# A change to a kernel

A Trainium2 kernel in raw Bass for eight cores. Each change is traced through the code before it is run; then its result is given, and at the end why.

## The inputs

From the reference program:

~~~python
kernel_name = 'mk_xattn_ffn_d2_seqx_r4_b39f3d'
~~~

The reference program's inputs, by name, type and shape, before any split over the cores:

~~~text
x: float32 [4, 512, 512]
ctx_2048: float32 [4, 512, 512]
L0_ffn_Wr: float32 [512, 8]
L0_ffn_br: float32 [8]
L0_ffn_W1: float32 [512, 2048]
L0_ffn_b1: float32 [2048]
L0_ffn_W2: float32 [2048, 512]
L0_ffn_b2: float32 [512]
L0_ffn_A1: float32 [8, 16, 512]
L0_ffn_B1: float32 [8, 2048, 16]
L0_ffn_A2: float32 [8, 16, 2048]
L0_ffn_B2: float32 [8, 512, 16]
L1_xattn_Wq: float32 [512, 512]
L1_xattn_bq: float32 [512]
L1_xattn_Wkv: float32 [512, 1024]
L1_xattn_bkv: float32 [1024]
L1_xattn_Wp: float32 [512, 512]
L1_xattn_bp: float32 [512]
L1_ffn_w1: float32 [2048, 512]
L1_ffn_g1: float32 [512]
L1_ffn_w2: float32 [512, 2048]
L1_ffn_g2: float32 [2048]
~~~

## The kernel

This version passes the check below. Parts that the changes do not touch are left out, as marked.

~~~python
from contextlib import ExitStack
import concourse.bass as bass
from concourse import mybir
F32 = mybir.dt.float32
F32R = mybir.dt.float32r
BF16 = mybir.dt.bfloat16
F16 = mybir.dt.float16
U16 = mybir.dt.uint16
I16 = mybir.dt.int16
U32 = mybir.dt.uint32
ALU = mybir.AluOpType
ACT = mybir.ActivationFunctionType
AX = mybir.AxisListType.X
P = 128
CORES = 8
T = 2048
TQ = T // CORES
QT = TQ // P
D = 512
F = 2048
NB = 4
KB = D // P
FB = F // P
TT = T // P
E = 8
R = 16
H = 16
HD = D // H
HG = P // HD
G = H // HG
RING = HG + 1
# ... lines 32 to 55 left out
def blocks(ap, b):
    return ap.rearrange("p (a b) -> p a b", b=b)
# ... lines 58 to 68 left out
def row(ap1, n):
    return ap1.rearrange("(o n) -> o n", o=1).to_broadcast([P, n])
# ... lines 71 to 79 left out
def build_front(nc, c, a, s):
    RF = 4
    CHUNKS = 2 * NB
    UV = KB * NB
# ... lines 84 to 90 left out
    LOOPED = (KB - 1) * NB
    with ExitStack() as ctx:
        m = Memory(nc, ctx)
        X, CTX = c["x"], c["ctx"]
        parts = Parts(c["sk"][:, :, :].rearrange("p r t -> p (r t)"))
        VT = parts.take(2, T)
        WA = parts.take(RA, F // 2)
        WVQ = parts.take(KB + 1, D)
        WV = WVQ[:, 1:KB + 1, :].rearrange("p g (q n) -> p g q n", n=P)
        WQ = WVQ[:, 0:KB, :]
        ZQ = parts.take(KB, TQ)
        qz = c["qz"][:, :, :, :, :].rearrange("p t g h q -> p (t g h q)")
        parts = Parts(qz)
        CWB, XQ, XQT = parts.take(NB, KB, P), parts.take(QT * D), parts.take(KB, TQ)
        BK, BQ = c["o"][:, 0, :], c["o"][:, 1, :]
        BIAS2, B2, Z = c["wp"][:, 0, :], c["wp"][:, 1, :], c["wp"][:, 2:2 + QT, :]
# ... lines 107 to 114 left out
        am = m.sb("f_am", [P, H])
        rq = m.sb("f_rq", [P, H])
# ... lines 117 to 136 left out
        DG = blocks(MIX[:, :], P)
# ... lines 138 to 149 left out
        dd = m.sb("f_cross_scale", [P, QT, NB, KB])
        VTB = m.sb("f_vT_steps", [P, 2, T], BF16)
# ... lines 152 to 154 left out
        SKA = m.sb("f_key_scales", [P, H, TT])
        with ExitStack() as early:
# ... lines 157 to 159 left out
            CWU = e.sb("f_cross_w_scaled", [P, NB, D])
# ... lines 161 to 163 left out
        ACC, PT2 = c["banks"][:, 0:QT, :], c["banks"][:, QT, :]
# ... lines 165 to 167 left out
        YB = ((PH[:, 0, :], PH[:, 1, :], ACC[:, 0, :], ACC[:, 1, :]), (PT2[:, :], KTR[:, :], PH[:, 0, :], PH[:, 1, :]))
        S = lambda k: m.sem("f_" + k)
        con_s = S("constants")
        first_in = [S("ctx_first_in_%d" % t) for t in range(NB)]
        ctx_in = {n: S("ctx_in_%d" % n) for n in range(1, NB)}
# ... lines 173 to 183 left out
        pv_s, vt_s, vtb_s, vtr_s, vi_s = (S("v_" + k) for k in ("product", "added", "steps", "transposed", "copied"))
# ... lines 185 to 193 left out
        of_pe = lambda step: (of_pe_s, ONCE_BY_PE.index(step) + 1)
        of_act = lambda step: (of_act_s, ONCE_BY_ACT.index(step) + 1)
# ... lines 196 to 198 left out
        t2r_s, ffn_s, z2p_s, zq_s, pq_s, qf_s, qi_s, qtr_s = (S(k) for k in (
            "t2_masked", "experts_ready", "z2_transposed", "z2T_ready", "q_product", "q_added", "q_steps", "q_transposed"))
        qz_s, v_s, p_s = S("q_zeroed"), S("vector_steps"), S("pool_steps")
        c["carry"] = {"wv3": WV[:, KB - 1, :, :], "bv3": c["bv3"], "product": pv_s, "added": vt_s,
                      "pq": pq_s, "qf": qf_s, "qi": qi_s, "bq": BQ}
        SMALL = ((WRS, WR), (A1S, A1))
        raw = lambda f: RAW[:, f % RF, :]
        W1B = lambda f: blocks(raw(f)[:, 0:KB * P], P)
# ... lines 207 to 209 left out
        W1L = lambda f: blocks(LOW[:, f % RF, 0:KB * P], P)
        W2L = lambda f: LOW[:, f % RF, (KB + 1) * P:(KB + 1) * P + D]
        PIECES = [(g, n) for g in range(KB) for n in range(NB)]
# ... lines 213 to 230 left out
        def own_in(eng):
            for t in range(NB):
# ... lines 233 to 235 left out
        with nc.Block() as block:
            @block.sync
            def _(sp):
                def load_ctx(n):
                    sp.dma_start(CTX[:, NB * n:NB * (n + 1), :, :].rearrange("p t k n -> p (t k n)"), a["ctxT"][n]).then_inc(ctx_in[n], 16)
# ... lines 241 to 244 left out
                def load_half(n):
                    if n >= RA:
                        sp.wait_ge(wabs_s, n - RA + 1)
                    if n < CHUNKS:
                        of = a["w1T"][n // 2 * P:(n // 2 + 1) * P, n % 2 * (F // 2):(n % 2 + 1) * (F // 2)]
                        sp.dma_start(WA[:, n % RA, :], of).then_inc(wabs_in[n % RA], 16)
                    else:
                        of = a["w2T"][(n - CHUNKS) * 2 * P:(n - CHUNKS + 1) * 2 * P, :]
                        sp.dma_start(blocks(WA[:, n % RA, :], D), of.rearrange("(f p) n -> p f n", p=P)).then_inc(wabs_in[n % RA], 16)
                def load_wv(g):
                    sp.dma_start(WVQ[:, 1 + g, :], a["Wv"][g]).then_inc(wv_in[g], 16)
                for t in range(NB):
# ... lines 257 to 261 left out
                sp.dma_start(blocks(WR[:, :], E), a["Wr"].rearrange("(k p) e -> p k e", p=P)).then_inc(wr_in, 16)
                sp.dma_start(blocks(A1[:, :], P), a["A1T"].rearrange("(k p) e -> p k e", p=P)).then_inc(a1_in, 16)
# ... lines 264 to 266 left out
                sp.dma_start(BR[:, :], row(a["br"], E)).then_inc(br_in, 16)
                sp.dma_start(WKR[:, :, :], a["Wkv"][:, 0:D].rearrange("(k p) n -> p k n", p=P)).then_inc(wk_in, 16)
                sp.dma_start(BK[:, :], row(a["bk"], D)).then_inc(bk_in, 16)
# ... lines 270 to 275 left out
                sp.dma_start(BIAS2[:, :], row(a["b2"], D)).then_inc(b2_in, 16)
# ... lines 277 to 280 left out
                sp.dma_start(BQ[:, :], row(a["bq"], D)).then_inc(q_in, 16)
                for n in range(RA, EARLY_ABS + RA):
                    load_half(n)
                for f in range(FB):
# ... lines 285 to 289 left out
                    if f == 8:
                        sp.wait_ge(pv_s, LOOPED)
                        sp.dma_start(WQ, a["Wq"].rearrange("(k p) n -> p k n", p=P)).then_inc(q_in, 16)
                sp.wait_ge(*of_act("key_scales_copied"))
                for n in range(2):
                    sp.dma_start(s["skT"].rearrange("h (t n) -> (h t) n", n=P)[n * P:(n + 1) * P, :], SKT[:, n, :]).then_inc(sk_out, 16)
                sp.wait_ge(sk_out, 32)
                for head in range(HG):
                    if head == 0:
                        sp.wait_ge(vtb_s, KB - 1)
                    if head == 2:
                        sp.wait_ge(wabs_s, 2 * CHUNKS)
                    if head == 3:
                        sp.wait_ge(pq_s, QT)
                    sp.dma_start(c["sk"][:, head, :], row(s["skT"][head], T)).then_inc(c["sk_in"][head], 16)
# ... lines 305 to 353 left out
            def _(act):
                def high(to, of):
                    return act.copy(to.bitcast(F32R), of)
# ... lines 357 to 366 left out
                def high_ctx(t):
                    if t < NB:
                        act.wait_ge(first_in[t], 16)
                    else:
                        act.wait_ge(ctx_in[t // NB], 16)
# ... lines 372 to 385 left out
                def v_copied(i):
                    g, h = i // 2, i % 2
                    act.wait_ge(vtr_s, i + 1)
                    act.copy(c["v"][:, 8 * h:8 * h + 8, g * P:(g + 1) * P], blocks(KTR[:, :].bitcast(BF16), P)).then_inc(vi_s, 1)
                def k_copied(t):
                    act.wait_ge(ktr_s, t + 1)
                    act.copy(c["kT"][:, :, t * P:(t + 1) * P], blocks(KTR[:, 0:256].bitcast(BF16), P)).then_inc(kt_s, 1)
# ... lines 393 to 396 left out
                for b in range(NB):
# ... lines 398 to 405 left out
                act.copy(XQT, blocks(KTR[:, :].bitcast(BF16), TQ)).then_inc(of_act_s, 1)
# ... lines 407 to 412 left out
                act.wait_ge(wr_s, NB)
# ... lines 414 to 419 left out
                for j in range(QT):
                    act.wait_ge(zp_s, j + 1)
                    high(ZTS[:, 0, :, j * P:(j + 1) * P], blocks(ACC[:, j, :], P)).then_inc(zh_s, 1)
# ... lines 423 to 468 left out
                act.copy(SKT[:, :, :], blocks(KTR[:, 0:2 * P], P)).then_inc(of_act_s, 1)
                v_added(LOOPED)
                for j in range(QT):
                    act.wait_ge(z2p_s, j + 1)
                    act.copy(ZQ[:, :, j * P:(j + 1) * P], blocks(PH[:, j, :], P)).then_inc(zq_s, 1)
# ... lines 474 to 476 left out
                for j in range(2):
                    here = slice(HD * j, HD * (j + 1))
                    act.copy(c["qz"][here, 0, :, j, :], blocks(PH[here, 0, 0:256].bitcast(BF16), P))
            @block.vector
            def _(dve):
# ... lines 482 to 499 left out
                def v_steps(g):
                    vt, sv = VT[:, g % 2, :], c["sv"][:, g:g + 1]
                    dve.wait_ge(vt_s, NB * (g + 1))
# ... lines 503 to 506 left out
                    if g >= 2:
                        dve.wait_ge(vtr_s, 2 * (g - 1))
                    dve.tensor_scalar(VTB[:, g % 2, :], vt, ROUND, None, ALU.subtract).then_inc(vtb_s, 1)
                def head_steps(product, b, scales, scale, added, scales_ready=None):
                    heads = blocks(QK[:, :], HD)
# ... lines 512 to 520 left out
                    st.then(dve.tensor_tensor(blocks(KR[:, :], HD), heads, bcast(rq[:, :], HD), ALU.mult))
# ... lines 522 to 531 left out
                for t in range(NB):
# ... lines 533 to 547 left out
                zb = blocks(zz, P)
# ... lines 549 to 554 left out
                for j in range(QT):
                    st.did(dve.tensor_tensor(dd[:, j, :, :], blocks(dw[:, :], KB), dx[:, KB * j:KB * (j + 1)].unsqueeze(1).to_broadcast([P, NB, KB]), ALU.mult))
                for b in range(NB):
# ... lines 558 to 561 left out
                for j in range(QT):
                    for k in range(KB):
# ... lines 564 to 567 left out
                        for b in range(NB):
                            here = X[:, j, b * P:(b + 1) * P]
                            last = dve.scalar_tensor_tensor(here, YB[j][k][:, b * P:(b + 1) * P], dd[:, j, b, k:k + 1], here, ALU.mult, ALU.add)
                            if b < NB - 1:
# ... lines 572 to 580 left out
                for j in range(QT):
                    dve.wait_ge(zh_s, j + 1)
                    here = slice(j * P, (j + 1) * P)
                    minus(dve, ZTS[:, 1, :, here], blocks(ACC[:, j, :], P), ZTS[:, 0, :, here]).then_inc(zl_s, 1)
# ... lines 585 to 589 left out
                st.then(dve.tensor_tensor(lg[:, :, :], blocks(PT2[:, 0:QT * E], E), BR[:, :].unsqueeze(1).to_broadcast([P, QT, E]), ALU.add))
# ... lines 591 to 613 left out
                st.did(dve.tensor_copy(MT[:, :, :].rearrange("p k t -> p (k t)"), ACC[:, 1, 0:TQ].bitcast(BF16)))
# ... lines 615 to 624 left out
                for f in range(FB):
# ... lines 626 to 644 left out
                    if f == MEANS_AT:
                        dve.wait_ge(*of_pe("ffn_w_totals"))
                        st.then(dve.tensor_reduce(wt[:, :], blocks(KTR[:, 0:2 * CHUNKS], CHUNKS), AX, ALU.add))
# ... lines 648 to 661 left out
                for j in range(QT):
                    dve.wait_ge(ffn_s, j + 1)
                    st.then(dve.scalar_tensor_tensor(X[:, j, :], ACC[:, j, :], top[:, j, 0:1], X[:, j, :], ALU.mult, ALU.add))
# ... lines 665 to 669 left out
                dve.wait_ge(pq_s, 1)
                head_steps(ACC[:, 0, :], BQ, c["sq"][:, 0, :], float(HD) ** -0.5, (qf_s, 1))
# ... lines 672 to 674 left out
                for j in range(2, HG):
                    here = slice(HD * j, HD * (j + 1))
                    dve.tensor_copy(c["qz"][here, 0, :, j, :], blocks(PH[here, 0, 0:256].bitcast(BF16), P))
            @block.tensor
            def _(pe):
# ... lines 680 to 684 left out
                both = lambda of: (of(0), of(1))
# ... lines 686 to 699 left out
                def v_part(i, q):
# ... lines 701 to 708 left out
                    step = pe.matmul(kp(("v", i)), WV[:, g, q, :], CTX[:, NB * n:NB * (n + 1), q, :], start=(q == 0), stop=(q == KB - 1))
                    if q == KB - 1:
                        step.then_inc(pv_s, 1)
# ... lines 712 to 714 left out
                def v_transpose(i):
# ... lines 716 to 720 left out
                    last.then_inc(vtr_s, 1)
# ... lines 722 to 748 left out
                def down(f):
# ... lines 750 to 755 left out
                    for j in range(QT):
                        last = product(ACC[:, j, :], both(lambda h: MIXS[:, f % 2, h, j * P:(j + 1) * P]), (W2H[:, f % 2, :], W2L(f)), f == 0, False)
# ... lines 758 to 763 left out
                pe.wait_ge(aw_s, NB)
# ... lines 765 to 768 left out
                    v_product(i)
                pe.wait_ge(xq_s, 1)
                for k in range(KB):
                    for j in range(QT):
                        at = (k * QT + j) * (P // 2)
                        last = pe.transpose(KTR[:, at:at + P // 2].bitcast(BF16), XQ[:, j * D + k * P:j * D + (k + 1) * P], c["identb"][:, :])
                last.then_inc(of_pe_s, 1)
                pe.wait_ge(*of_act("xqT_ready"))
                pe.wait_ge(wr_s, NB)
                pe.wait_ge(rw_s, 1)
                for j in range(QT):
                    for k in range(KB):
                        if j == 1 and k >= 2:
                            pe.wait_ge(ya_s, k - 1)
                        pe.matmul(YB[j][k], XQT[:, k, j * P:(j + 1) * P], CWB[:, :, k, :], start=True, stop=True).then_inc(y_s, 1)
                v_product(3)
                v_product(4)
                for j in range(QT):
                    pe.wait_ge(z_s, QT + j + 1)
                    z_transpose(ACC[:, j, :], j, zp_s)
                v_product(5)
                pe.wait_ge(sl0_s, 1)
                pe.wait_ge(zl_s, QT)
                for k in range(KB):
                    last = product(PT2[0:E, 0:TQ], both(lambda h: WRS[:, h, k * E:(k + 1) * E]), zT(k), k == 0, k == KB - 1)
                last.then_inc(of_pe_s, 1)
                w1(0)
                pe.wait_ge(*of_act("logitsT_copied"))
                for j in range(QT):
                    last = pe.transpose(PT2[:, j * E:(j + 1) * E], LGT[:, j * P:(j + 1) * P], c["ident"][0:E, 0:E])
                last.then_inc(of_pe_s, 1)
                pe.wait_ge(sl0_s, 2)
                for k in range(KB):
                    last = product(KTR[:, 0:TQ], both(lambda h: A1S[:, h, k, :]), zT(k), k == 0, k == KB - 1)
                last.then_inc(of_pe_s, 1)
                v_product(6)
                pe.wait_ge(mk_s, 2 * QT)
                for k in range(2):
                    for j in range(QT):
                        at = (k * QT + j) * (P // 2)
                        last = pe.transpose(ACC[:, 1, at:at + P // 2].bitcast(BF16), MK[:, k, j, :], c["identb"][:, :])
                last.then_inc(of_pe_s, 1)
                pe.wait_ge(mk_s, 3 * QT)
                for j in range(QT):
                    last = pe.matmul(PT2[:, j * P:(j + 1) * P], c["ones"][:, :], DG[:, j, :], start=True, stop=True)
                last.then_inc(of_pe_s, 1)
                k_product(0)
                for f in range(FB):
                    adapter(f, 0)
                    if f + 1 < FB:
                        w1(f + 1)
                    if f == MEANS_AT:
                        pe.wait_ge(wabs_s, 2 * CHUNKS)
                        turn(("w", 0))
                        pe.matmul(KTR[:, 0:2 * CHUNKS], c["ones"][:, :], c["wabs"][:, :, :].rearrange("p w k -> p (w k)"),
                                  start=True, stop=True).then_inc(of_pe_s, 1)
                    if f in V_TURN_AT:
                        v_transpose(2 * V_TURN_AT[f])
                    if loop_piece(f) is not None:
                        v_product(loop_piece(f))
                    if f + 1 < TT:
                        k_product(f + 1)
                    if f in V_TURN_AT:
                        v_transpose(2 * V_TURN_AT[f] + 1)
                    if f == FB - 1:
                        v_part(LOOPED, 0)
                    pe.wait_ge(g_s, f * 2 + 1)
                    adapter(f, 1)
                    if f >= 1:
                        down(f - 1)
                    k_transpose(f)
                v_part(LOOPED, 1)
                pe.wait_ge(sk_s, 1)
                turn(("s", 0))
                for n in range(2):
                    last = pe.transpose(KTR[:, n * P:(n + 1) * P], SKA[:, n * (H // 2):(n + 1) * (H // 2), :].rearrange("p h t -> p (h t)"), c["ident"][:, :])
                last.then_inc(of_pe_s, 1)
                down(FB - 1)
                v_part(LOOPED, 2)
                pe.wait_ge(t2r_s, 1)
# ... lines 849 to 872 stand in the diff
    ON_DVE = (1, 4, 7)
    ON_ACT = tuple(u for u in range(U) if u not in ON_DVE)
    LAST_ON_ACT = (0, 2)
    NW = G * QT
    SLOTS = 3
    STEP = float(2 ** 24)
    with ExitStack() as ctx:
        m = Memory(nc, ctx)
        K, V, Q, O = c["kT"], c["v"], c["qz"], c["o"]
        SK, sk_in = c["sk"], c["sk_in"]
        S = m.sb("d_scores", [P, HG, T])
        PI = m.sb("d_steps", [P, HG, T], U16)
        PT = m.sb("d_stepsT", [P, U, HALF], U16)
        mx = m.sb("d_max", [P, NW, HG, 2])
        ms = m.sb("d_minus_largest", [P, NW, HG])
        nb = m.sb("d_bias", [P, NW, HG])
        nsq = m.sb("d_minus_sq", [P, QT, H])
        rs = m.sb("d_sum", [P, 2, HG])
        rr = m.sb("d_rsum", [P, 2, HG])
        WM = m.sb("d_w", [P, 2, F])
        WI = m.sb("d_w_rounded", [P, F // 4], I16)
        PS = m.ps("d_ps", [P, 2, HALF])
        PP = c["banks"]
        CTX, VT3 = c["ctx"], c["vt3"]
        QK = c["o"][:, 0, :]
        KR, KI = c["wp"][:, 0, 0:D // 2].bitcast(I16), c["wp"][:, 0, D // 2:D].bitcast(BF16)
        VTB = c["wp"][:, 1:3, :].rearrange("p k n -> p (k n)").bitcast(BF16)
        am = m.sb("d_am", [P, H])
        rq = m.sb("d_rq", [P, H])
        av = m.sb("d_av", [P, 1])
        rv = m.sb("d_rv", [P, 1])
        carry = c["carry"]
        WV3, pv_s, vt_s, pq_s, qf_s, qi_s = (carry[n] for n in ("wv3", "product", "added", "pq", "qf", "qi"))
        V_DONE = KB * NB
        TURN_AT = {3: 0, 4: 1}
        VALUES_AT = (7, 9, 11, 13)
        TWICE = 20
        qtr_s, qz_s, vs_s, vb_s, vtr_s, vi_s = (m.sem("d_" + n) for n in (
            "q_transposed", "q_copied", "value_scale", "value_steps", "values_transposed", "values_copied"))
        PO = m.ps("d_po", [P, 2, HG, HD])
        wp_in, q_s, wi_s = m.sem("d_wp_in"), m.sem("d_pool_steps"), m.sem("d_w_steps")
        wm_in = [m.sem("d_w_in_%d" % n) for n in range(2)]
        sc_s, mx_s, nsq_s, nb_s, exp_s = (m.sem("d_" + k) for k in ("scores_ready", "scaled", "minus_sq", "bias_ready", "exp_done"))
        pt_s = m.sem("d_products")
        tr_s, eva_s, evd_s, o_s, v_s = (m.sem("d_" + k) for k in (
            "transposed", "copied_by_scalar", "copied_by_vector", "o_ready", "vector_steps"))
        def on_act(w):
            return ON_ACT if w + 1 < NW else LAST_ON_ACT
        def on_dve(w):
            return tuple(u for u in range(U) if u not in on_act(w))
        with nc.Block() as block:
            @block.sync
            def _(sp):
# ... lines 926 to 962 stand in the diff
                    pool.wait_ge(wm_in[n % 2], 16 * (n // 2 + 1))
                    here = slice(i * (F // 4), (i + 1) * (F // 4))
                    scale = c["iw"][:, 0:1] if n < NB else c["si"][:, 4 * (n - NB) + i:4 * (n - NB) + i + 1]
                    to = c["w1i"][:, n, here] if n < NB else c["w2i"][:, 4 * (n - NB) + i, :]
# ... lines 967 to 978 stand in the diff
                    for j in range(HG):
                        head = HG * (w // QT) + j
                        at = w * HG + j
                        pool.wait_ge(mx_s, w * U + 2 * j + 2)
                        q.then(pool.tensor_scalar(ms[:, w, j:j + 1], mx[:, w, j, 0:1], mx[:, w, j, 1:2], nsq[:, w % QT, head:head + 1], ALU.max, ALU.mult))
                        pool.tensor_scalar(nb[:, w, j:j + 1], ms[:, w, j:j + 1], LN255, None, ALU.add).then_inc(nb_s, 1)
                        if 1 <= at <= TWICE:
                            ternary((at - 1) // HG, (at - 1) % HG)
                        if at >= TWICE:
                            ternary(w, j)
                        if at in VALUES_AT:
                            value_steps(VALUES_AT.index(at))
                        if w == NW - 1:
                            pool.wait_ge(wp_in, 16)
                            q.did(pool.tensor_scalar(c["wp"][:, j, :], c["wp"][:, j, :], c["sv"][:, j:j + 1], STEP, ALU.mult, ALU.mult))
            @block.scalar
            def _(act):
                def copy_out(w, u):
                    act.wait_ge(tr_s, w * U + u + 1)
                    if w >= 1:
                        act.wait_ge(pt_s, (w - 1) * U + u + 1)
                    act.copy(PT[:, u, :].bitcast(U32), PP[:, u % SLOTS, :].bitcast(U32)).then_inc(eva_s, 1)
                def exp(w, j):
                    act.wait_ge(nb_s, w * HG + j + 1)
                    if w >= 1:
                        act.wait_ge(tr_s, w * U - U + 2 * j + 2)
                    act.activation(PI[:, j, :], S[:, j, :], ACT.Exp, bias=nb[:, w, j:j + 1],
                                   scale=c["sq"][:, w % QT, HG * (w // QT) + j:HG * (w // QT) + j + 1],
                                   accum_out=rs[:, w % 2, j:j + 1]).then_inc(exp_s, 1)
                def value_added(n):
                    act.wait_ge(pv_s, V_DONE - NB + n + 1)
                    act.activation(VT3[:, n * D:(n + 1) * D], PP[:, n - 2 if n == 2 else 2, :], ACT.Identity, bias=c["bv3"][:, KB - 1:KB]).then_inc(vt_s, 1)
                def values_copied(h):
                    act.wait_ge(vtr_s, h + 1)
                    act.copy(V[:, 8 * h:8 * h + 8, (KB - 1) * P:KB * P], blocks(PP[:, 2, :].bitcast(BF16), P)).then_inc(vi_s, 1)
                def queries_copied():
                    act.wait_ge(qtr_s, 1)
                    for j in range(HG):
                        here = slice(HD * j, HD * (j + 1))
                        act.copy(Q[here, 1, :, j, :], blocks(PP[here, 1, 0:256].bitcast(BF16), P)).then_inc(qz_s, 1)
                for w in range(NW):
                    for j in range(HG):
                        exp(w, j)
                        before = w - 1 if j == 0 else w
                        for u in on_act(before):
                            if (u // 2 + 1) % HG == j and before >= 0:
# ... lines 1025 to 1032 stand in the diff
                for u in on_act(NW - 1):
                    if u // 2 == HG - 1:
                        copy_out(NW - 1, u)
                act.preload_act_table(ACT.Square)
            @block.vector
            def _(dve):
                st = Steps(dve, v_s)
                def maxima(w, u):
                    j, h = u // 2, u % 2
                    head = HG * (w // QT) + j
                    if h == 0:
                        dve.wait_ge(sk_in[head % RING], 16 * (head // RING + 1))
                    dve.wait_ge(sc_s, w * U + u + 1)
                    if h == 0 and w >= 1:
                        dve.wait_ge(exp_s, (w - 1) * HG + j + 1)
                    dve.tensor_tensor_reduce(S[:, j, h * HALF:(h + 1) * HALF], PS[:, u % 2, :],
                                             SK[:, head % RING, h * HALF:(h + 1) * HALF], 1.0, -3.0e38,
                                             ALU.mult, ALU.max, mx[:, w, j, h:h + 1]).then_inc(mx_s, 1)
                def scale_tile(w, between):
                    for u in range(U):
                        maxima(w, u)
                        between(u)
                    between(U)
                def inverse_sums(w):
                    dve.wait_ge(exp_s, w * HG + HG)
                    st.did(dve.reciprocal(rr[:, w % 2, :], rs[:, w % 2, :]))
                def output(w):
                    st.settle()
                    dve.wait_ge(pt_s, w * U + U)
                    dve.tensor_tensor(blocks(O[:, w % QT, w // QT * P:(w // QT + 1) * P], HD), PO[:, w % 2, :, :],
                                      bcast(rr[:, w % 2, :], HD), ALU.mult).then_inc(o_s, 1)
                def copy_out(w, u):
                    dve.wait_ge(tr_s, w * U + u + 1)
                    if w >= 1:
                        dve.wait_ge(pt_s, (w - 1) * U + u + 1)
                    dve.tensor_copy(PT[:, u, :].bitcast(U32), PP[:, u % SLOTS, :].bitcast(U32)).then_inc(evd_s, 1)
                def minus_scales(t):
                    dve.tensor_scalar(nsq[:, t, :], c["sq"][:, t, :], -1.0, None, ALU.mult).then_inc(nsq_s, 1)
                def second_queries(u):
                    heads = blocks(QK, HD)
                    if u == 1:
                        dve.wait_ge(pq_s, QT)
                        dve.tensor_tensor(QK, PP[:, 1, :], carry["bq"], ALU.add).then_inc(qf_s, 1)
                    if u == 2:
                        dve.wait_ge(qf_s, QT)
                        st.did(dve.tensor_reduce(am[:, :], heads, AX, ALU.max, apply_absolute_value=True))
                    if u == 3:
                        st.settle()
                        st.then(dve.tensor_scalar(c["sq"][:, 1, :], am[:, :], float(HD) ** -0.5 / QMAX, 1e-8, ALU.mult, ALU.max))
                        st.did(dve.reciprocal(rq[:, :], c["sq"][:, 1, :]))
                        minus_scales(1)
                        st.settle()
                        st.then(dve.tensor_scalar(rq[:, :], rq[:, :], float(HD) ** -0.5, None, ALU.mult))
                        st.did(dve.tensor_tensor(blocks(KR, HD), heads, bcast(rq[:, :], HD), ALU.mult))
                    if u == 4:
                        st.settle()
                        dve.tensor_copy(KI, KR).then_inc(qi_s, 1)
                def value_scale():
                    sv = c["sv"][:, KB - 1:KB]
                    dve.wait_ge(vt_s, V_DONE)
                    st.then(dve.tensor_reduce(av[:, :], VT3[:, :], AX, ALU.max, apply_absolute_value=True))
                    st.then(dve.tensor_scalar(sv, av[:, :], 1.0 / QMAX, 1e-8, ALU.mult, ALU.max))
                    dve.reciprocal(rv[:, :], sv).then_inc(vs_s, 1)
                minus_scales(0)
                scale_tile(0, second_queries)
                for w in range(NW):
                    def between(u):
                        if u == 2 and w >= 1:
                            output(w - 1)
                        if u == 4 and w == 0:
                            value_scale()
                        if u == U:
                            inverse_sums(w)
                        for v in on_dve(w):
                            if u == v + 2 or (u == U and v + 2 > U):
                                copy_out(w, v)
                    if w + 1 < NW:
                        scale_tile(w + 1, between)
                    else:
                        for u in range(U + 1):
                            between(u)
                        output(w)
            @block.tensor
            def _(pe):
                def scores(w, u):
                    j, h = u // 2, u % 2
                    if w * U + u >= 2:
                        pe.wait_ge(mx_s, w * U + u - 1)
                    for q in range(2):
                        at = h * HALF + q * 512
                        last = pe.matmul(PS[:, h, q * 512:(q + 1) * 512], Q[:, w % QT, w // QT, j, :], K[:, w // QT, at:at + 512],
                                         start=True, stop=True)
                    last.then_inc(sc_s, 1)
                def copied(w, u):
                    if u in on_act(w):
                        pe.wait_ge(eva_s, w * len(ON_ACT) + on_act(w).index(u) + 1)
                    else:
                        pe.wait_ge(evd_s, w * len(ON_DVE) + on_dve(w).index(u) + 1)
                def transposes(w, u):
                    j, h = u // 2, u % 2
                    if h == 0:
                        pe.wait_ge(exp_s, w * HG + j + 1)
                    if w == 0 and u == 0:
                        pe.wait_ge(vt_s, V_DONE - 1)
                    if w == 0 and u == 1:
                        pe.wait_ge(qz_s, HG)
                    if w == 0 and u == 2:
                        pe.wait_ge(vt_s, V_DONE)
                    if u == 2 and w - 1 in TURN_AT:
                        pe.wait_ge(vi_s, TURN_AT[w - 1] + 1)
                    if u >= SLOTS:
                        copied(w, u - SLOTS)
                    elif w >= 1:
                        copied(w - 1, max(v for v in range(U) if v % SLOTS == u))
                    for t in range(8):
                        at = h * HALF + t * P
                        last = pe.transpose(PP[:, u % SLOTS, t * 64:(t + 1) * 64].bitcast(BF16), PI[:, j, at:at + P].bitcast(BF16), c["identb"][:, :])
                    last.then_inc(tr_s, 1)
                def products(w, u):
                    j, h = u // 2, u % 2
                    copied(w, u)
                    if u == 0 and w == NW - QT:
                        pe.wait_ge(vi_s, 2)
                    if u == 0 and w >= 1:
                        pe.wait_ge(o_s, w)
                    for t in range(8):
                        at = HG * (w // QT) + j
                        last = pe.matmul(PO[:, w % 2, j, :], PT[:, u, t * P:(t + 1) * P].bitcast(F16), V[:, 8 * h + t, HD * at:HD * (at + 1)],
                                         start=(h == 0 and t == 0), stop=(h == 1 and t == 7))
                    last.then_inc(pt_s, 1)
                def value_part(i):
                    n, k = 2 + i // KB, i % KB
                    step = pe.matmul(PP[:, 0 if n == 2 else 2, :], WV3[:, k, :], CTX[:, NB * n:NB * (n + 1), k, :], start=(k == 0), stop=(k == KB - 1))
                    if k == KB - 1:
                        step.then_inc(pv_s, 1)
                def queries_transposed():
                    pe.wait_ge(qi_s, QT)
                    for g in range(G):
                        last = pe.transpose(PP[:, 1, g * 64:(g + 1) * 64].bitcast(BF16), KI[:, g * P:(g + 1) * P], c["identb"][:, :])
                    last.then_inc(qtr_s, 1)
                def values_transposed(w, h):
                    copied(w, 5)
                    pe.wait_ge(vb_s, 2 * h + 2)
                    for t in range(8):
                        last = pe.transpose(PP[:, 2, t * 64:(t + 1) * 64].bitcast(BF16), VTB[:, (8 * h + t) * P:(8 * h + t + 1) * P], c["identb"][:, :])
                    last.then_inc(vtr_s, 1)
# ... lines 1179 to 1187 stand in the diff
                    scores(1, u)
                for w in range(NW):
                    for j in range(HG):
                        transposes(w, 2 * j)
                        transposes(w, 2 * j + 1)
                        for h in range(2):
                            ahead = w * U + U + 2 * j + 2 + h
                            if ahead < NW * U:
                                scores(ahead // U, ahead % U)
                            if j >= 1:
                                products(w, 2 * j - 2 + h)
                            elif w >= 1:
                                products(w - 1, U - 2 + h)
                    if w in TURN_AT:
                        values_transposed(w, TURN_AT[w])
                for h in range(2):
                    products(NW - 1, U - 2 + h)
def build_output_and_bitlinear(nc, c, a, out):
    with ExitStack() as ctx:
        m = Memory(nc, ctx)
        WP, W1I, W2I = c["wp"], c["w1i"], c["w2i"]
        BP, G1, G2 = c["bp"], c["g1"], c["g2"]
        OA, X = c["o"], c["x"]
        XI = m.sb("e_x_steps", [P, QT, D], BF16)
        OT = m.sb("e_oT", [P, QT, KB, P])
        XU = m.sb("e_centred", [P, D])
        stats = m.sb("e_stats", [P, 6])
        mv = m.sb("e_mv", [P, 2])
        ve = m.sb("e_ve", [P, 2])
        rp = m.sb("e_power", [P, 2])
        am = m.sb("e_am", [P, 4])
        mm = m.sb("e_clipped", [P, 2])
        rm = m.sb("e_inverse", [P, 2])
        sc = m.sb("e_scale", [P, 2])
        sh = m.sb("e_hidden_factor", [P, 1])
        ss = m.sb("e_ssq", [P, 1])
        af = m.sb("e_alpha_over_f", [P, 2])
        al = m.sb("e_alpha", [P, QT, 4])
        XIT = m.sb("e_x_stepsT", [P, KB, P], BF16)
        HU = m.sb("e_relu", [P, F])
        HR = m.sb("e_h", [P, F])
        HG = m.sb("e_hg", [P, F])
        SQ = m.sb("e_squares", [P, F])
        YI = m.sb("e_h_steps", [P, F], U16)
        YIT = m.sb("e_h_stepsT", [P, QT, FB, P], BF16)
        Y = m.sb("e_y", [P, QT, D])
        PH = m.ps("e_ph", [P, F])
        PX, PTR = c["banks"][:, 0, :], c["banks"][:, 1:3, :]
        PY = m.ps("e_py", [P, D])
        y_out = m.sem("e_y_out")
        otp_s, ot_s, px_s, xb_s, x3_s = (m.sem("e_" + k) for k in ("o_transposed", "oT_ready", "px_ready", "bias_added", "x3_ready"))
        ve_s, rp_s, m1_s, al_s = (m.sem("e_" + k) for k in ("variance_ready", "power_ready", "largest_ready", "alpha_ready"))
        vh_s, rph_s, m2_s, al3_s = (m.sem("e_" + k) for k in ("hidden_square_ready", "hidden_power_ready", "hidden_largest_ready", "out_factor_ready"))
        xi_s, xp_s, xt_s, h_s, relu_s, sq_s, hg_s, rr_s = (m.sem("e_" + k) for k in (
            "x_steps_ready", "x_transposed", "xT_ready", "h_ready", "relu_ready", "h_squared", "hg_ready", "h_fourth_summed"))
        yi_s, yp_s, yta_s, ytd_s, py_s, y_s = (m.sem("e_" + k) for k in (
            "h_steps_ready", "h_transposed", "hT_copied_by_scalar", "hT_copied_by_vector", "py_ready", "y_ready"))
        v_s, p_s = m.sem("e_vector_steps"), m.sem("e_pool_steps")
        halves = [slice(h * F // 2, (h + 1) * F // 2) for h in range(2)]
        ON_DVE = lambda i, h: i == 0 or h == 1
        N_ACT = lambda i: sum(not ON_DVE(t, h) for t in range(i + 1) for h in range(2))
        N_DVE = lambda i: sum(ON_DVE(t, h) for t in range(i + 1) for h in range(2))
        def copy_hidden(eng, i, h, done):
            eng.wait_ge(yp_s, i * 2 + h + 1)
            to, of = YIT[:, i, 8 * h:8 * h + 8, :].rearrange("p f t -> p (f t)"), PTR[:, h, :].bitcast(U16)
            copy = eng.tensor_copy if done is ytd_s else eng.copy
            copy(to, of).then_inc(done, 1)
        def x_transposed(eng, copy, i):
            eng.wait_ge(xp_s, i + 1)
            if i >= 1:
                eng.wait_ge(h_s, 2 * i)
            copy(XIT[:, :, :].rearrange("p k t -> p (k t)"), PTR[:, 1, 0:D // 2].bitcast(BF16)).then_inc(xt_s, 1)
        with nc.Block() as block:
            @block.sync
            def _(sp):
                for t in range(QT):
                    sp.wait_ge(y_s, t + 1)
                    sp.dma_start(out[t * P:(t + 1) * P, :], Y[:, t, :]).then_inc(y_out, 16)
                sp.wait_ge(y_out, 16 * QT)
            @block.gpsimd
# ... lines 1268 to 1292 left out
            def _(act):
# ... lines 1294 to 1310 left out
                for t in range(QT):
                    act.wait_ge(otp_s, t + 1)
                    act.copy(OT[:, t, :, :], blocks(PTR[:, 0, :], P)).then_inc(ot_s, 1)
# ... lines 1314 to 1468 left out
def build_program(nc, a, scratch, out):
    with ExitStack() as ctx:
        m = Memory(nc, ctx)
        c = {"ones": m.sb("ones", [P, P]), "ident": m.sb("ident", [P, P]), "identb": m.sb("identb", [P, P], BF16),
             "expert": m.sb("expert", [P, P]), "power": m.sb("power", [P, 16]), "first_power": m.sb("first_power", [P, 1]),
             "wabs": m.sb("weight_sums", [P, 2, 2 * NB]), "mw": m.sb("weight_means", [P, 5]),
             "sq": m.sb("query_scales", [P, QT, H]), "sv": m.sb("value_scales", [P, KB]),
             "iw": m.sb("weight_inverse", [P, 2]), "si": m.sb("w2_scale", [P, FB]),
             "x": m.sb("x", [P, QT, D]),
             "kT": m.sb("key_stepsT", [P, G, T], BF16), "v": m.sb("value_steps", [P, TT, D], BF16),
# ... lines 1479 to 1484 left out
        c["vt3"] = m.sb("last_values", [P, T])
        c["o"] = m.sb("attention_out", [P, QT, D])
        c["wp"] = m.sb("wp_scaled", [P, KB, D])
# ... lines 1488 to 1491 left out
        c["w1i"], c["w2i"] = blocks(half(0), F), blocks(half(1), D)
        c["sk"] = m.sb("key_scales_bcast", [P, RING, T])
        c["sk_in"] = [m.sem("key_scales_in_%d" % j) for j in range(RING)]
        c["gains_in"] = m.sem("gains_in")
        late = lambda n: c["sk"][:, (H + n) % RING, :]
# ... lines 1497 to 1500 left out
SCRATCH = {"skT": ([H, T], F32)}
def laid_out(inp):
# ... lines 1503 to 1509 left out
    shared = {
# ... lines 1511 to 1517 left out
        "Wp": i["L1_xattn_Wp"], "bp": i["L1_xattn_bp"],
        "w1T": tr(i["L1_ffn_w1"]), "g1": i["L1_ffn_g1"], "w2T": tr(i["L1_ffn_w2"]), "g2": i["L1_ffn_g2"],
        "g2T": tr(i["L1_ffn_g2"].reshape(FB, P)),
    }
    x = i["x"].reshape(T, D)
    ctxT = i["ctx_2048"].reshape(NB, D // P, P, KB, P).transpose(0, 4, 1, 3, 2).reshape(NB, P, KB * D)
    per_batch = CORES // NB
# ... lines 1525 to 1529 left out
def kernel(**inputs):
# ... lines 1531 to 1541 left out
    return np.concatenate([r.results[core]["out"] for core in range(CORES)], axis=0).reshape(NB, D, D)
~~~

## The check

Each version is built for the chip and then run in the instruction-level simulator with its race detector on. The run must end, and the outputs must be finite and agree with the reference within bounds. A version can fail by a data race, a semaphore race, a deadlock, NaN or inf, wrong values, a read of memory that it has not written, or a refusal by the build. The simulator fills memory that was never written with NaN and refuses most reads of bytes that still belong to an earlier tile. The race detector takes semaphore waits and drains, with what follows from them, as order. Queue order serves between TensorE's matmuls and transposes, except in the row-tile case below; on another engine it does not order a compute instruction's write after an earlier compute instruction's read, whatever the distance. It also counts as data races, when nothing orders them, two engines on one PSUM bank and 32-partition quadrant, reads included; two matmuls from different row tiles of one tiling mode into one bank and quadrant; and two Pool instructions in which different Q7 cores both read or both write the same 16 partitions, the cores being counted from each operand's start partition. A wait on an engine's compute instruction covers its earlier compute instructions. Most reads of SBUF or PSUM bytes last written under another tensor's name are refused, padding included.

## Change 1, to the kernel above

~~~diff
--- before.py
+++ after.py
@@ -849,24 +849,29 @@
                 for j in range(QT):
                     pe.wait_ge(q_in, 48)
                     pe.matmul(ACC[:, j, :], TA[:, 0, j * P:(j + 1) * P], B2[:, :], start=False, stop=True).then_inc(ffn_s, 1)
-                def q_product(t):
-                    pe.wait_ge(zq_s, t + 1)
-                    for k in range(KB):
-                        last = pe.matmul(ACC[:, t, :], ZQ[:, k, t * P:(t + 1) * P], WQ[:, k, :], start=(k == 0), stop=(k == KB - 1))
-                    last.then_inc(pq_s, 1)
+                def q_part(t, k):
+                    if k == 0:
+                        pe.wait_ge(zq_s, t + 1)
+                    step = pe.matmul(ACC[:, t, :], ZQ[:, k, t * P:(t + 1) * P], WQ[:, k, :], start=(k == 0), stop=(k == KB - 1))
+                    if k == KB - 1:
+                        step.then_inc(pq_s, 1)
                 v_part(LOOPED, 3)
                 v_part(LOOPED + 1, 0)
                 v_part(LOOPED + 1, 1)
                 pe.wait_ge(z_s, 2 * QT + 1)
                 z_transpose(PH[:, 0, :], 0, z2p_s)
                 v_part(LOOPED + 1, 2)
-                q_product(0)
+                for k in range(KB):
+                    q_part(0, k)
                 pe.wait_ge(z_s, 2 * QT + 2)
                 z_transpose(PH[:, 1, :], 1, z2p_s)
                 v_part(LOOPED + 1, 3)
-                q_product(1)
+                for k in range(2):
+                    q_part(1, k)
                 pe.wait_ge(qi_s, 1)
                 steps_transpose(PH[:, 0, :], KI[:, 0, :]).then_inc(qtr_s, 1)
+                for k in range(2, KB):
+                    q_part(1, k)
 def build_attention(nc, c, a, s):
     U = 2 * HG
     HALF = T // 2
@@ -926,37 +931,29 @@
                 def slot_free(head):
                     g, j = (head - RING) // HG, (head - RING) % HG
                     sp.wait_ge(mx_s, (g * QT + QT - 1) * U + 2 * j + 2)
-                def load_w(n):
-                    if n >= 2:
-                        sp.wait_ge(wi_s, HG * (n - 1))
-                    if n < NB:
-                        sp.dma_start(WM[:, n % 2, :], a["w1T"][n * P:(n + 1) * P, :]).then_inc(wm_in[n % 2], 16)
-                    else:
-                        of = a["w2T"][(n - NB) * 4 * P:(n - NB + 1) * 4 * P, :]
-                        sp.dma_start(blocks(WM[:, n % 2, :], D), of.rearrange("(f p) n -> p f n", p=P)).then_inc(wm_in[n % 2], 16)
-                load_w(0)
-                load_w(1)
+                def load_head(head):
+                    slot_free(head)
+                    sp.dma_start(SK[:, head % RING, :], row(s["skT"][head], T)).then_inc(sk_in[head % RING], 16)
                 sp.wait_ge(pv_s, V_DONE)
                 sp.dma_start(SK[:, HG, :], row(s["skT"][HG], T)).then_inc(sk_in[HG], 16)
                 for head in range(RING, H):
-                    if (head - RING) % HG == 0:
-                        load_w((head - RING) // HG * 2 + 2)
-                    slot_free(head)
-                    sp.dma_start(SK[:, head % RING, :], row(s["skT"][head], T)).then_inc(sk_in[head % RING], 16)
-                    if (head - RING) % HG == HG - 1:
-                        load_w((head - RING) // HG * 2 + 3)
-                    if head == H - 2:
-                        sp.wait_ge(vtr_s, 2)
-                        sp.dma_start(c["wp"][:, :, :], a["Wp"].rearrange("(k p) n -> p k n", p=P)).then_inc(wp_in, 16)
+                    load_head(head)
                 slot_free(H)
                 sp.dma_start(c["g2"], row(a["g2"], F)).then_inc(c["gains_in"], 16)
-                load_w(2 * NB - 1)
+                sp.wait_ge(vtr_s, 2)
+                sp.dma_start(c["wp"][:, :, :], a["Wp"].rearrange("(k p) n -> p k n", p=P)).then_inc(wp_in, 16)
                 slot_free(H + 1)
                 sp.dma_start(c["bp"], row(a["bp"], D)).then_inc(c["gains_in"], 16)
                 sp.dma_start(c["g1"], row(a["g1"], D)).then_inc(c["gains_in"], 16)
             @block.gpsimd
             def _(pool):
                 q = Steps(pool, q_s)
+                def load_w(n):
+                    if n < NB:
+                        pool.dma_start(WM[:, n % 2, :], a["w1T"][n * P:(n + 1) * P, :]).then_inc(wm_in[n % 2], 16)
+                    else:
+                        of = a["w2T"][(n - NB) * 4 * P:(n - NB + 1) * 4 * P, :]
+                        pool.dma_start(blocks(WM[:, n % 2, :], D), of.rearrange("(f p) n -> p f n", p=P)).then_inc(wm_in[n % 2], 16)
                 def ternary(n, i):
                     if n >= NB:
                         pool.wait_ge(pv_s, V_DONE)
@@ -967,12 +964,16 @@
                     q.then(pool.tensor_scalar(WI[:, :], WM[:, n % 2, here], scale, 0.0, ALU.mult, ALU.add))
                     pool.tensor_scalar(to, WI[:, :], 1.0, -1.0, ALU.min, ALU.max).then_inc(wi_s, 1)
                     pool.wait_ge(wi_s, n * HG + i + 1)
+                    if i == HG - 1 and n + 2 < 2 * NB:
+                        load_w(n + 2)
                 def value_steps(i):
                     pool.wait_ge(vs_s, 1)
                     here = slice(i * (T // 4), (i + 1) * (T // 4))
                     q.then(pool.tensor_scalar(WI[:, :], VT3[:, here], rv[:, 0:1], 0.0, ALU.mult, ALU.add))
                     pool.tensor_scalar(VTB[:, here], WI[:, :], QMAX, -QMAX, ALU.min, ALU.max).then_inc(vb_s, 1)
                     pool.wait_ge(vb_s, i + 1)
+                load_w(0)
+                load_w(1)
                 for w in range(NW):
                     if w < QT:
                         pool.wait_ge(nsq_s, w + 1)
@@ -1025,8 +1026,9 @@
                                 copy_out(before, u)
                         if w == 0 and j == 0:
                             value_added(2)
+                        if w == 0 and j == 1:
                             queries_copied()
-                        if w == 0 and j == 1:
+                        if w == 0 and j == 2:
                             value_added(3)
                         if j == 0 and w - 1 in TURN_AT:
                             values_copied(TURN_AT[w - 1])
@@ -1179,9 +1181,9 @@
                 scores(0, 0)
                 for u in range(1, U):
                     scores(0, u)
-                    value_part(u - 1)
                     if u == 6:
                         queries_transposed()
+                    value_part(u - 1)
                 value_part(U - 1)
                 pe.wait_ge(qz_s, HG)
                 for u in range(2):
~~~

### Trace

1. Hunks in order.
- Front, PE: `q_product` becomes `q_part(t, k)`. For t=1, parts k=0,1 go before `steps_transpose(PH[:, 0, :], ...)` and k=2,3 after it. Touched: ACC banks 0 and 1, PH bank 0, `zq_s`, `pq_s`, `qi_s`, `qtr_s`, ZQ and WQ inside `c["sk"]`.
- Attention, sync: the `load_w` calls are gone, and the Wp load now comes after `slot_free(H)` and the g2 load. Touched: WM, SK, `c["wp"]`, `wm_in`, `wp_in`, `gains_in`.
- Attention, Pool: `load_w` is issued by `pool.dma_start`, with 0 and 1 up front and n+2 at the end of ternary (n, 3).
- Attention, ACT: `queries_copied()` moves from w=0 j=0 to w=0 j=1, and `value_added(3)` from j=1 to j=2. Touched: PP banks 1 and 2, Q, VT3, `qz_s`, `vt_s`.
- Attention, PE: `queries_transposed()` moves ahead of `value_part(5)`. Touched: PP bank 1, `qtr_s`.

2. Front split: does the transpose in the middle of the group damage the group? The group in ACC[:, 1, :] has start at k=0 and stop at k=3. The transpose goes to PH[:, 0, :], another bank. The Trainium skill's PSUM page limits the clearing of written-bits to the bank written, so ACC bank 1 keeps its bits, and k=2,3 add to k=0,1.
PE waits `qi_s` 1 between the parts. DVE reaches that after `dve.wait_ge(pq_s, 1)`, which `q_part(0, 3)` supplied. No wait by DVE on `pq_s` 2 is printed before it. This closes for the printed lines; the body that increments `qi_s` in the front is left out.

3. Front memory: can head 3's load overwrite WQ while k=2,3 still read it? The load stands behind `sp.wait_ge(pq_s, QT)` with QT=2, and the second increment now comes from `q_part(1, 3)`, the last reader. ZQ may reach into head 4. That load waits `pv_s` 16, raised by a later PE matmul, which covers the earlier ones. Both are ordered.

4. Pool loads: is WM's slot free before load n+2? `ternary(n, 3)` does `pool.wait_ge(wi_s, n * HG + i + 1)` and then `load_w(n + 2)`. For n=0 the wait is `wi_s` 4, after the last write derived from WM[:, 0, :]. The read of WM into WI precedes it through `q.then`. The last trip with a load is n=5, giving n+2=7; n=6 gives 8, which is not below 8. `wm_in[0]` receives 16, 32, 48, 64 for n=0,2,4,6, and each is waited as 16*(n//2+1), with the next load issued only after that. The DMA has no cast that is visible and no PSUM operand.

5. Sync: Wp moved behind `slot_free(16)`. There g=(16-5)//4=2 and j=3, so the wait is `mx_s` (4+1)*8+8=48, the end of w=5. `vtr_s` 2 comes after w=4 on PE. Pool needs `wp_in` only at w=7. KI in wp[:, 0] is read by `queries_transposed`, earlier on PE than `vtr_s` 2. No cycle shows here.

6. PE opening: is `queries_transposed` at u=6 ahead of `value_part(5)` satisfiable? It waits `qi_s` 2. DVE raises that in `second_queries(4)`, after `maxima(0, 4)`, which needs `sc_s` 5 from `scores(0, 4)`. That was issued earlier. `scores(0, 6)` waits `mx_s` 5, also reachable. Bank 1 is read by DVE at u=1, before `qi_s` 2, while value parts use bank 0 (i=0..3) and bank 2 (i=4..7). This place is fine.
Next come `value_part(5)`, `scores(0, 7)`, `value_part(6)` and `value_part(7)`. `pv_s` goes 14 to 15 at i=3 and to 16 at i=7.

7. PE after the opening: `value_part(U - 1)`, then `pe.wait_ge(qz_s, HG)`, that is `qz_s` >= 4, then scores(1, 0) and scores(1, 1). Only then comes the w loop with `transposes(0, 0)`. No transposes call is printed earlier, and `tr_s` is incremented only by `last.then_inc(tr_s, 1)` in `transposes`. So while PE stands at this wait, `tr_s` is 0.

8. ACT by hand, w=0. ON_DVE=(1,4,7), so ON_ACT=(0,2,3,5,6).
- j=0: exp(0, 0) waits `nb_s` 1; before=-1, so no copy; `value_added(2)` waits `pv_s` 16-4+2+1=15, which is reached. `vt_s` rises to 15.
- j=1: exp(0, 1) waits `nb_s` 2. Then before=0, and the loop over units tests `(u // 2 + 1) % HG == j`. For u=0: (0+1)%4=1, which matches. `copy_out(0, 0)` runs `act.wait_ge(tr_s, w * U + u + 1)`, that is `tr_s` >= 1.
- Only after that does `if w == 0 and j == 1: queries_copied()` come. It holds the sole increments of this `qz_s`, four of them.

9. Question: can anything break this loop? ACT waits `tr_s` 1, which PE issues after `qz_s` 4. PE waits `qz_s` 4, which ACT issues after `tr_s` 1. Each queue takes its waits in program order. The front's `qz_s` is another semaphore (`q_zeroed`), while this one is `d_q_copied`. DVE and Pool never increment either. In the version before, `queries_copied()` stood at j=0, ahead of any `copy_out`, so PE's wait was met before `tr_s` was needed. The cycle is closed and does not depend on timing.

10. `value_added(3)` at j=2: it comes after copy_out(0, 2) and (0, 3), and those wait `tr_s` 3 and 4. PE's `transposes(0, 2)` waits `vt_s` 16 under `if w == 0 and u == 2`, which is raised only by `value_added(3)`. That is a second cycle of the same shape: ACT at j=2 runs exp(0, 2), copies u=2 (`tr_s` 3), and `tr_s` 3 needs `vt_s` 16. It would block even if the first were absent.

11. Weighing: the front split, the Pool loads and the sync order show no race or stale read in the printed lines. The ACT moves put both `queries_copied` and `value_added(3)` behind `copy_out` waits on transposes that themselves wait for them. The first cycle, PE at `qz_s` 4 against ACT at `tr_s` 1, occurs on every schedule and precedes any output. The forecast is a hang in the attention phase at w=0.

Verdict before the run: it deadlocks (chance of passing: 2 in 100).

### Result

The version deadlocked.

~~~text
DeadlockException: Deadlock detected!
simulate(): machine quiescent with 21 timeline(s) still parked — deadlock:
  core 0 I-2448: parked on SemWait { wait: SyncWait { sync_type: semaphore, id: 213, ant_name: Some("d_scaled"), wait_mode: sem_ge_imm, wait_value: Some(10), wait_reg: None }, receive_overhead_ns: 0 }
  core 0 I-2514: parked on SemWait { wait: SyncWait { sync_type: semaphore, id: 213, ant_name: Some("d_scaled"), wait_mode: sem_ge_imm, wait_value: Some(10), wait_reg: None }, receive_overhead_ns: 35 }
  core 0 I-2829: parked on SemWait { wait: SyncWait { sync_type: semaphore, id: 218, ant_name: Some("d_transposed"), wait_mode: sem_ge_imm, wait_value: Some(1), wait_reg: None }, receive_overhead_ns: 8 }
[cut]
~~~

## Trying a fix

Steps 8 to 10 found it. I-2829, parked on `d_transposed` 1, is ACT in `copy_out(0, 0)`; `d_scaled` 10 is the count of Pool at w=1 and `slot_free(5)`. PE's line is cut. Both moved calls must precede the copies of their own j, keeping the later exps first.

~~~diff
--- before.py
+++ after.py
@@ -1021,4 +1021,8 @@
                     for j in range(HG):
                         exp(w, j)
+                        if w == 0 and j == 1:
+                            queries_copied()
+                        if w == 0 and j == 2:
+                            value_added(3)
                         before = w - 1 if j == 0 else w
                         for u in on_act(before):
@@ -1027,8 +1031,4 @@
                         if w == 0 and j == 0:
                             value_added(2)
-                        if w == 0 and j == 1:
-                            queries_copied()
-                        if w == 0 and j == 2:
-                            value_added(3)
                         if j == 0 and w - 1 in TURN_AT:
                             values_copied(TURN_AT[w - 1])
~~~

`qz_s` 4 now needs only `exp(0, 1)` and `qtr_s` 1, and `vt_s` 16 only `copy_out(0, 0)`, `exp(0, 2)` and `pv_s` 16. Pool gives `nb_s` 3 from `mx_s` 6, which the opening scores supply, so both cycles open. No count or space total changes. The remaining risk is a second fault behind the hang, in the Pool loads or the front split through left-out lines; steps 2 to 5 make that small. Chance of passing: 89 in 100.

The patched version passed the check.

The run confirms that both waits now open. That holds for the simulator, as the patched version was not run on a chip. The patch cures the fault and gives up no move of the change; against change 1, it only sets `queries_copied()` ahead of `copy_out(0, 0)` and `value_added(3)` ahead of the copies at j=2.

## Why change 1 failed

The deciding rule is that a queue does not pass an unmet wait. It comes from the code's order and agrees with the "unsatisfiable set of dependencies / semaphore waits" of the Trainium skill's page on debugging hangs. Before the change, `queries_copied()` at j=0 preceded every `copy_out`, and `value_added(3)` at j=1 preceded `copy_out(0, 2)`. A chip would hang too, though that is not run.

The trace in hindsight. The forecast of a deadlock was right, and by the real cause. Steps 7 to 9 decided it, and step 10's second cycle is real as well. The patched version has neither, since `queries_copied()` precedes `copy_out(0, 0)` and `value_added(3)` precedes `copy_out(0, 2)`.

The pass also supports, for the simulator and for the version as a whole, the closures on the split query product, the Pool-issued loads and the later Wp load, which the repair leaves as they were. Step 2 left open the front body that raises `qi_s`, and step 3 rests on the left-out value of `RA`.

To carry over. When a step that raises a semaphore is moved later on one engine's queue, list the waits it now stands behind, and check that none of them can be met only after some engine has passed a wait for that same step's count, whether directly or through further engines.
